# A change to a kernel

A Trainium2 kernel in raw Bass. Each change is traced through the code before it is run; then its result is given, and at the end why.

## The inputs

The reference program's inputs, by name, type and shape:

~~~text
L0_attn_x: float32 [8, 512, 256]
L0_attn_ln_w: float32 [2, 256]
L0_attn_ln_b: float32 [2, 256]
L0_attn_in_proj_w: float32 [2, 1160, 256]
L0_attn_conv_w: float32 [2, 640, 4]
L0_attn_conv_b: float32 [2, 640]
L0_attn_dt_bias: float32 [2, 8]
L0_attn_A_log: float32 [2, 8]
L0_attn_D: float32 [2, 8]
L0_attn_rms_w: float32 [2, 512]
L0_attn_out_proj_w: float32 [2, 256, 512]
L0_ffn_gate_w: float32 [256, 8]
L0_ffn_gate_b: float32 [8]
L0_ffn_w1: float32 [8, 256, 2048]
L0_ffn_b1: float32 [8, 2048]
L0_ffn_w2: float32 [8, 1024, 256]
L0_ffn_b2: float32 [8, 256]
~~~

## The kernel

This version passes the check below. Parts that the changes do not touch are left out, as marked.

~~~python
from contextlib import ExitStack
import concourse.bass as bass
from concourse import mybir
F32 = mybir.dt.float32
F16 = mybir.dt.float16
I32 = mybir.dt.int32
U32 = mybir.dt.uint32
ALU = mybir.AluOpType
ACT = mybir.ActivationFunctionType
AX = mybir.AxisListType
P = 128
NB, T, D = 8, 512, 256
# ... lines 13 to 22 left out
NE, FF = 8, 1024
NF = FF // P
NTOK = NB * T
NTILE = NTOK // P
W1N, W2N = KD * 2 * FF, NF * D
WEX = W1N + W2N
S1, S2 = 16.0, 32.0
SG = 1.0 / S1
# ... lines 31 to 33 left out
WB = 3
NJ = (2 * NTOK) // P + NE - 1
NJ += -NJ % WB
NJT = NJ + WB
LG = NK
CLEAR_STEPS = 10
CLEAR = (NJ - NTILE) // CLEAR_STEPS
assert CLEAR * CLEAR_STEPS == NJ - NTILE
# ... lines 42 to 50 left out
def at_least(eng, sem, count):
    if isinstance(count, int) and count <= 0:
        return
    eng.wait_ge(sem, count)
class Chain:
    def __init__(self, eng, sem, per, unit):
        self.eng, self.sem, self.base, self.per, self.n = eng, sem, per * unit, per, 0
# ... lines 58 to 63 left out
def quarter(n):
    a, b = n * WEX // 4, (n + 1) * WEX // 4
    cuts = [a, W1N, b] if a < W1N < b else [a, b]
    return [(u, v, S1 if v <= W1N else S2) for u, v in zip(cuts, cuts[1:])]
class Step:
    def __init__(self, u, half, layer, parity, fills, half_base, first=False, last=False, s3=False):
        self.u, self.h, self.layer, self.q = u, half, layer, parity
# ... lines 71 to 93 left out
def schedule(eng, body, prologue, epilogue):
    prologue(Step(-1, -1, 0, 1, FIRST, 0))
    body(Step(0, 0, 0, 0, PLAIN, 7, first=True))
    with eng.Fori(0, 3) as i:
# ... lines 98 to 102 left out
    with eng.Fori(0, 2) as i:
# ... lines 104 to 108 left out
def build(nc, x, w_in, conv_w, conv_b, ln_w, ln_b, dt_bias, a_log, d_skip, rms_w, w_out,
# ... lines 110 to 114 left out
    answer = nc.dram_tensor("answer", [NJ * P, D], F32, kind="Internal").ap()
    ctx = ExitStack()
    with ctx:
        def sb(name, shape, dt=F32):
            return ctx.enter_context(nc.sbuf_tensor(name, shape, dt))
        def sem(name):
            return ctx.enter_context(nc.semaphore(name))
# ... lines 122 to 132 left out
        jrow = sb("jrow", [P, NJT])
        jdum = sb("jdum", [P, NJT])
        jrow_i = sb("jrow_i", [P, NJT], I32)
        jdum_i = sb("jdum_i", [P, NJT], I32)
# ... lines 137 to 139 left out
        arena = sb("arena", [P, ARENA])
        def carver():
            at = [0]
            def carve(*shape, dt=F32, peek=False):
                n = 1
                for s in shape:
                    n *= s
                if dt is F16:
                    n //= 2
                ap = arena[:, at[0]:at[0] + n]
                assert at[0] + n <= ARENA, at[0] + n
                if not peek:
                    at[0] += n
                if dt is not F32:
                    ap = ap.bitcast(dt)
                if len(shape) == 2:
                    ap = ap.rearrange("p (a b) -> p a b", a=shape[0])
                elif len(shape) == 3:
                    ap = ap.rearrange("p (a b c) -> p a b c", a=shape[0], b=shape[1])
                elif len(shape) == 4:
                    ap = ap.rearrange("p (a b c d) -> p a b c d", a=shape[0], b=shape[1], c=shape[2])
                return ap
            return carve
        carve = carver()
# ... lines 164 to 191 left out
        wout_raw.append(carve(NCT, D, peek=True))
# ... lines 193 to 206 left out
        g = carve(2, NH, HD)
        ob = carve(2, NK, D)
        x1b = carve(2, NK, D)
        carve = carver()
        w_raw = carve(WEX)
        w_split = carve(2, 2, WEX, dt=F16)
        b1a, b1v = carve(NE, 2 * NF), carve(NE, NF)
        b2a = carve(NE, D)
# ... lines 215 to 221 stand in the diff
        behind, shift = carve(NTILE, NE - 1), carve(NTILE)
        rows_u = carve(NTILE, 2)
        nt, end = carve(NE), carve(NE)
        tcmp = carve(NE, NTILE)
        j128 = carve(NTILE)
        cmp_, cmp_nt = carve(NJT, NE), carve(NJT, NE)
        ej, stj, usedj, tmpj = carve(NJT), carve(NJT), carve(NJT), carve(NJT)
        plan_f = carve(3 * NJT + 2 * NE + WB)
        plan_i = carve(3 * NJT + 2 * NE + WB, dt=I32)
# ... lines 231 to 242 left out
        pa = [ctx.enter_context(nc.psum_tensor(f"pa{i}", [P, T], F32)) for i in range(2)]
        pe_ = [ctx.enter_context(nc.psum_tensor(f"pe{i}", [P, T], F32)) for i in range(2)]
        pt = ctx.enter_context(nc.psum_tensor("pt", [P, T], F32))
        pm = ctx.enter_context(nc.psum_tensor("pm", [P, T], F32))
        py = ctx.enter_context(nc.psum_tensor("py", [P, T], F32))
        pz = ctx.enter_context(nc.psum_tensor("pz", [P, T], F32))
        CBT, BTR, CS = pm[:, 0:P], pm[:, P:P + DS], pm[:, P + DS:P + DS + 3 * NH]
        OUT = pm[:, T - D:T]
# ... lines 251 to 293 left out
        scattered = [sem("scattered0"), sem("scattered1")]
        c_dve1, c_dve2, c_dve3 = sem("c_dve1"), sem("c_dve2"), sem("c_dve3")
        c_act, c_prep, c_pool = sem("c_act"), sem("c_prep"), sem("c_pool")
        hop = sem("hop")
        plan_done = sem("plan_done")
        padded = sem("padded")
        w_raw_in = sem("w_raw_in")
        w_have = sem("w_have")
# ... lines 302 to 308 stand in the diff
        late_w = sem("late_w")
        xq_in = [sem(f"xq_in{i}") for i in range(WB)]
        f_t_full, f_t_free = sem("f_t_full"), sem("f_t_free")
        f_full = [sem(f"f_full{i}") for i in range(4)]
        silu_done = [sem("silu_done0"), sem("silu_done1")]
        act_done = sem("act_done")
        o_full, o_ready = sem("o_full"), sem("o_ready")
        ans_out = [sem(f"ans_out{i}") for i in range(WB)]
        c_plan = sem("c_plan")
        idx_ready = sem("idx_ready")
        x1_back = sem("x1_back")
        low_sum = sem("low_sum")
        got = [sem("got0"), sem("got1")]
        f_sum, f_var, f_rs, f_out = sem("f_sum"), sem("f_var"), sem("f_rs"), sem("f_out")
        f_scale = sem("f_scale")
        cleared = sem("cleared")
        low_rows = sem("low_rows")
        low_got = sem("low_got")
        out_done = [sem("out_done0"), sem("out_done1")]
# ... lines 328 to 334 stand in the diff
            return ap.unsqueeze(2).to_broadcast([ap.shape[0], NH, HD])
        block = ctx.enter_context(nc.Block())
        @block.sync
        def _(sp):
            def turned(v):
                if v == 0:
                    return 1, 1
                return 0, 1 + 6 * v if v <= 10 else 69 + 8 * (v - 11)
            def load_hln(w):
                q = w % 2
                if w >= 2:
                    bank, fills = turned(w - 2)
                    sp.wait_ge(a_full[bank], fills)
                if w < NB:
                    sp.dma_start(hln[:, q], rows(x, w)).then_inc(hln_in[q], 16)
                else:
                    b = min(w - NB, NB - 1)
                    sp.wait_ge(stored[b % 2], 16 * (b // 2 + 1) + 16)
                    sp.dma_start(hln[:, q], rows(h1, b)).then_inc(hln_in[q], 16)
            load_hln(0)
            n_params = [0]
            def param(dst, src):
                sp.dma_start(dst, src).then_inc(params, 16)
# ... lines 358 to 376 left out
            sp.wait_ge(consts, N_CONSTS)
            for s in range(2):
                row = DUMMY + (2 + s) * P
                sp.dma_start(queue[row:row + P, :], zeros[:, :]).then_inc(stored[s], 16)
            for u in range(MAMBA_UNITS + 1):
                q = u % 2
                if u < MAMBA_UNITS:
                    at_least(sp, h_ready, u - 1)
                    if u >= 2:
                        sp.wait_ge(hx_out[q], 16 * (min(u - 2, NB - 2 + q) // 2 + 1))
                    sp.dma_start(hres[:, q], rows(x, u) if u < NB else rows(hx, u - NB)).then_inc(hres_in[q], 16)
                if 1 <= u <= NB:
                    sp.wait_ge(h_ready, u)
                    sp.dma_start(rows(h1, u - 1), ob[:, 1 - q]).then_inc(stored[1 - q], 16)
                    sp.wait_ge(hx_ready, u)
                    sp.dma_start(rows(hx, u - 1), hres[:, 1 - q]).then_inc(hx_out[1 - q], 16)
                if 2 <= u < 2 + CLEAR_STEPS:
                    a, b = NTILE + (u - 2) * CLEAR, NTILE + (u - 1) * CLEAR
                    sp.dma_start(answer[a * P:b * P, :].rearrange("(j p) d -> p j d", p=P),
                                 zeros[:, :].unsqueeze(1).to_broadcast([P, CLEAR, D])).then_inc(cleared, 16)
                if u > NB:
                    b = u - 1 - NB
                    sp.wait_ge(x1_ready, b + 1)
                    sp.dma_start(x1_rows[b * T:(b + 1) * T, :].rearrange("(k p) d -> p k d", p=P),
# ... lines 401 to 403 left out
            sp.wait_ge(plan_done, 1)
            for e in range(NE):
                end_e = sp.value_load(plan_i[0:1, 3 * NJT + e:3 * NJT + e + 1], min_val=0, max_val=NTOK)
                sp.dma_start(queue[bass.ds(end_e + e * QROWS, P), :], zeros[:, :]).then_inc(padded, 16)
            sp.wait_ge(padded, 16 * NE)
            for s in range(2):
                sp.wait_ge(scattered[s], 16 * 2 * NK * (NB // 2) + 16)
                sp.wait_ge(stored[s], 16 * NB + 16)
            def load_rows(i, r):
                row = sp.value_load(plan_i[0:1, bass.ds(WB * i + r, 1)], min_val=0, max_val=DUMMY + (WB - 1) * P)
                sp.dma_start(xq[:, r % WB], queue[bass.ds(row, P), :]).then_inc(xq_in[r % WB], 16)
            sp.wait_ge(cleared, 16 * CLEAR_STEPS)
            for r in range(WB):
                load_rows(0, r)
            sp.dma_start(b1a, b1).then_inc(bias_in, 16)
# ... lines 419 to 428 stand in the diff
                sp.dma_start(out[bass.ds((2 * i + q) * T, T), :].rearrange("(k p) d -> p k d", p=P),
                             fin[:, q]).then_inc(out_done[q], 16)
            with sp.Fori(0, NB // 2) as i:
                for q in range(2):
                    store_out(i, q)
            for q in range(2):
                sp.wait_ge(out_done[q], 16 * (NB // 2))
        @block.tensor
        def _(pe):
            def fill(st, name, product):
                bank, before = st.fill(name)
                at_least(pe, a_free[bank], before)
                product(pa[bank]).then_inc(a_full[bank], 1)
# ... lines 442 to 481 left out
            def s3_fill(st, name):
# ... lines 483 to 491 left out
                elif name == "lg":
                    for n in ("t0", "t1"):
                        bank, before = st.fill(n)
                        pe.wait_ge(a_free[bank], before + 1)
# ... lines 496 to 514 left out
            def chunk_a(c):
# ... lines 516 to 520 left out
                at_least(pe, pt_free, c.use("a"))
# ... lines 522 to 524 left out
                at_least(pe, pm_free, c.use("a"))
# ... lines 526 to 530 left out
                for h in range(2):
                    at_least(pe, e_free, 2 * n - 1 + h)
                    pe.matmul(pe_[h][:, :], tri_gt[:, :],
                              tri_a[:, c.kq, 4 * h:4 * h + 4, :].rearrange("p h t -> p (h t)"),
                              start=True, stop=True).then_inc(seg_full, 1)
            def chunk_z(c):
                pe.wait_ge(z_free, c.u6 + 2 * c.k - 1)
                pe.matmul(pz[:, :], cT[0:DS, c.q, c.k * P:(c.k + 1) * P],
                          state[0:DS, (c.k - 1) % 2].rearrange("p h d -> p (h d)"),
                          start=True, stop=True).then_inc(z_full, 1)
            def chunk_b(c):
# ... lines 542 to 544 left out
                at_least(pe, y_free, n)
# ... lines 546 to 548 left out
                if k < NK - 1:
                    pe.wait_ge(xw_ready, 3 * c.u + k + 1)
                    at_least(pe, z_free, u6 + 2 * k)
                    pe.wait_ge(pm_read, n + 1)
                    pe.matmul(pz[0:DS, :], bs[:, kq, :], xw[:, kq].rearrange("p h d -> p (h d)"),
# ... lines 554 to 598 left out
                do_fills(st, ["ln0", "ln1"] * s1)
                chunk_d(c[3])
                do_fills(st, ["z3"] * s1)
            def prologue(st):
                do_fills(st, FIRST[:-1])
                chunk_a(Chunk(st, NK))
                do_fills(st, FIRST[-1:])
            pe.wait_ge(consts, N_CONSTS)
# ... lines 607 to 637 stand in the diff
                            for n, (hl, x, d) in enumerate(passes):
                                ins = pe.matmul(bank[:, f * P:(f + 1) * P], w_split[:, p, hl, d * 2 * FF + col:d * 2 * FF + col + P],
                                                x[:, r, d, :], start=(n == 0), stop=(n == len(passes) - 1))
                        ins.then_inc(f_full[full], 1)
            def result(i, r, p):
                b = r % WB
                pe.wait_ge(o_ready, WB * i + (r + 1))
                for half in range(2):
                    pe.wait_ge(act_done, 2 * (WB * i + r) + half + 1)
                    passes = [(hl, a, f) for f in range(4 * half, 4 * half + 4) for hl, a in ((0, acth), (0, actl), (1, acth))]
                    for n, (hl, a, f) in enumerate(passes):
                        ins = pe.matmul(py[:, 0:D], a[:, b, f, :], part(p, hl, W1N + f * D, D),
                                        start=(half == 0 and n == 0), stop=(half == 1 and n == len(passes) - 1))
                ins.then_inc(o_full, 1)
# ... lines 652 to 684 stand in the diff
            def wait_fill(st, name):
                bank, before = st.fill(name)
                e.wait_ge(a_full[bank], before + 1)
                return bank, before
            def ln_out(st, name):
                bank, _ = wait_fill(st, name)
                d, ahead = int(name[2]), not (st.u == -1 and len(name) == 3) if isinstance(st.u, int) else True
                w, wq = (st.u + 2, st.q) if ahead else (0, 0)
                e.sem_inc(hop, 1)
                for dst in (uT[:, wq, 0, d, :], uf[:, d, :]):
                    ins = e.activation(dst, pa[bank][:, :], ACT.Identity,
                                       scale=lnw[:, bass.ds(w, 1), d], bias=lnb[:, bass.ds(w, 1), d])
                ins.then_inc(a_free[bank], 1)
            def spread(st, k):
                q, m = (st.q + k // NK) % 2, 4 * st.u + k
                at_least(e, seg_full, 2 * (m - 1))
                if k == NK:
                    e.wait_ge(a_ready, st.u + 2)
                for h in range(NH):
                    ins = e.activation(tri_a[:, k % 2, h], tri_le[:, :], ACT.Copy, scale=a_s[:, q, k % NK, h:h + 1])
                ins.then_inc(tri_ready, 1)
            def conv_first(st, c):
                idx = CONV_ORDER.index(c)
                l, m, mq = st.next_layer, 5 * (st.u + 1) + idx, (1 - st.q + idx) % 2
                bank, _ = wait_fill(st, c)
                at_least(e, xc_done, m - 1)
                ct = int(c[1])
                e.activation(acc[:, mq], pa[bank][:, :], ACT.Identity, scale=cw[:, l, ct, TAPS - 1:TAPS],
                             bias=cb[:, l, ct:ct + 1]).then_inc(acc_init, 1)
            def conv_tanh(st, c):
                idx = CONV_ORDER.index(c)
                mq = (1 - st.q + idx) % 2
                bank, before = st.fill(c)
                e.wait_ge(a_free[bank], before + 1)
                e.activation(th[:, mq], acc[:, mq], ACT.Tanh).then_inc(tanh_ready, 1)
            def z_tanh(st, k):
                bank, _ = wait_fill(st, f"z{k}")
                if k >= 2:
                    b2_, before = st.fill(f"z{k - 2}")
                    e.wait_ge(a_free[b2_], before + 1)
                e.activation(zt[:, k % 2], pa[bank][:, :], ACT.Tanh, scale=0.5 / S1).then_inc(zt_ready, 1)
            def softplus(st):
# ... lines 727 to 730 left out
                e.activation(l1, e1, ACT.Ln, bias=1.0).then_inc(sp_ln, 1)
            def chunk_a(c):
                n, kq = c.n, c.kq
                e.wait_ge(pt_full, c.use("a") + 1)
                at_least(e, xd_ready, n - 1)
                e.activation(xs[:, kq].rearrange("p h d -> p (h d)"), pt[:, :], ACT.Copy).then_inc(pt_free, 1)
                e.wait_ge(pm_full, c.use("a") + 1)
                e.activation(ex[:, kq].rearrange("p s h -> p (s h)"), CS, ACT.Exp)
                e.activation(bs[:, kq], BTR, ACT.Copy).then_inc(pm_read, 1)
                at_least(e, m_done, n - 1)
                for h in range(2):
                    e.wait_ge(seg_full, 2 * n + h + 1)
                    e.activation(decay[:, kq, 4 * h:4 * h + 4].rearrange("p h t -> p (h t)"), pe_[h][:, :],
                                 ACT.Exp).then_inc(e_free, 1)
            def chunk_c(c):
                q, n, kq = c.q, c.n, c.kq
                e.wait_ge(pt_full, c.use("o") + 1)
                e.activation(gT[:, kq, 0].rearrange("p c t -> p (c t)"), pt[:, :], ACT.Copy, scale=SG).then_inc(gh_ready, 1)
                e.wait_ge(g_ready, n + 1)
                at_least(e, ss_ready, n)
                e.activation(junk, g[:, kq].rearrange("p h d -> p (h d)"), ACT.Square,
                             accum_out=ss[:, q, c.k:c.k + 1]).then_inc(ss_ready, 1)
            def chunk_d(c):
# ... lines 754 to 756 left out
                e.activation(ob[:, c.q, c.k, :], OUT, ACT.Copy, scale=1.0 / S2).then_inc(pm_free, 1)
            def x1_out(st, d):
                bank, _ = wait_fill(st, f"t{d}")
                e.activation(x1T[:, d, :], pa[bank][:, :], ACT.Copy).then_inc(a_free[bank], 1)
# ... lines 761 to 763 left out
            def high_parts(n):
                if n == 0:
                    e.wait_ge(w_raw_in, 64)
                for a, b, scale in quarter(n):
                    ins = e.activation(w_split[:, 0, 0, a:b], w_raw[:, a:b], ACT.Copy, scale=scale)
# ... lines 769 to 850 left out
            e.wait_ge(params, 16 * N_PARAMS)
            e.activation(aneg, aneg, ACT.Exp).then_inc(c_prep, 1)
            def high_weights(l):
                e.activation(win[:, l, 0], win_raw[:, l], ACT.Copy, scale=S1).then_inc(high_w, 1)
                e.wait_ge(c_prep, 3 + l)
                e.activation(wout[:, l, 0], wout_raw[l], ACT.Copy).then_inc(high_w, 1)
            high_weights(0)
# ... lines 858 to 880 stand in the diff
            for r in range(WB):
                tile(0, r)
            with e.Fori(1, NJ // WB) as i:
                for r in range(WB):
                    tile(i, r)
            def normalise(i, first):
                for q in range(2):
# ... lines 888 to 892 left out
                    e.sem_inc(hop, 1)
                    for k in range(LG):
                        ins = e.activation(fin[:, q, k], fsum[:, q, k], ACT.Identity, scale=frs[:, q, k:k + 1],
                                           bias=fnb[:, q, k:k + 1])
                    ins.then_inc(f_out, 1)
            normalise(0, True)
            with e.Fori(1, NB // 2) as i:
                normalise(i, False)
        @block.vector
        def _(dve):
            def ln_stats(w, hw, wq):
# ... lines 904 to 908 left out
                dve.sem_inc(hop, 1)
# ... lines 910 to 914 left out
            def ln_apply(w, wq):
                dve.wait_ge(ln_rs, w + 1)
                for k in range(NK):
                    ins = dve.tensor_scalar(hln[:, wq, k, :], hln[:, wq, k, :], mv[:, k, 0:1], rs[:, k:k + 1],
                                            ALU.subtract, ALU.mult)
                ins.then_inc(ln_done, 1)
            def wait_fill(st, name):
                bank, before = st.fill(name)
                dve.wait_ge(a_full[bank], before + 1)
                return bank, before
            def u_low(w, wq, d, bank, fills):
                dve.wait_ge(a_free[bank], fills)
                dve.tensor_tensor(uT[:, wq, 1, d, :], uf[:, d, :], uT[:, wq, 0, d, :], ALU.subtract).then_inc(ul_ready, 1)
            def u_lows(st):
                for d in range(KD):
                    bank, before = st.fill(f"ln{d}")
                    u_low(st.u + 2, st.q, d, bank, before + 1)
            def g_low(c):
                dve.wait_ge(gh_ready, c.n + 1)
                dve.scalar_tensor_tensor(gT[:, c.kq, 1].rearrange("p c t -> p (c t)"), pt[:, :], SG,
                                         gT[:, c.kq, 0].rearrange("p c t -> p (c t)"), ALU.mult,
                                         ALU.subtract).then_inc(pt_free, 1)
            def dt_first(st):
                l, v = st.next_layer, st.u + 1
                bank, _ = wait_fill(st, "dt")
                src = pa[bank][:, 0:NK * NH].rearrange("p (k h) -> p k h", k=NK)
                ins = dve.scalar_tensor_tensor(dtr, src, 1.0 / S1, dtb[:, l].unsqueeze(1).to_broadcast([P, NK, NH]),
# ... lines 942 to 951 left out
            def taps(st, c, ch):
                idx, ct, l = CONV_ORDER.index(c), int(c[1]), st.next_layer
                m, mq = 5 * (st.u + 1) + idx, (1 - st.q + idx) % 2
                bank, _ = st.fill(c)
                dve.wait_ge(acc_init, m + 1)
                for s in range(1, TAPS):
                    ins = dve.scalar_tensor_tensor(acc[:, mq, s:T], pa[bank][:, 0:T - s],
# ... lines 959 to 973 left out
            def z_gate(st, k):
                vq = 1 - st.q
                bank, _ = st.fill(f"z{k}")
                dve.wait_ge(zt_ready, 4 * (st.u + 1) + k + 1)
                dve.scalar_tensor_tensor(zs[:, vq, k, :], zt[:, k % 2], 1.0, pa[bank][:, :], ALU.add,
                                         ALU.mult).then_inc(a_free[bank], 1)
            def end_a(st):
                dve.wait_ge(ss_ready, 4 * st.u)
                dve.tensor_scalar(sve, ss[:, 1 - st.q], 1.0 / (4 * S1 * S1 * DI), EPS, ALU.mult, ALU.add).then_inc(sve_ready, 1)
# ... lines 983 to 998 left out
            def chunk_mix(c):
# ... lines 1000 to 1002 left out
                at_least(dve, y_full, n - 1)
                dve.tensor_tensor(mix[:, kq], decay[:, kq], cbm[:, kq].unsqueeze(1).to_broadcast([P, NH, P]),
                                  ALU.mult).then_inc(m_done, 1)
            def chunk_b1(c):
                if c.k > 0:
                    dve.wait_ge(z_full, c.u6 + 2 * c.k)
                    dve.tensor_tensor(y1[:, c.kq], pz.rearrange("p (h d) -> p h d", h=NH), over_p(ex[:, c.kq, 0]),
                                      ALU.mult).then_inc(z_free, 1)
            def chunk_b2(c):
                n, k, kq = c.n, c.k, c.kq
                dve.wait_ge(y_full, n + 1)
                at_least(dve, g_ready, n - 1)
# ... lines 1015 to 1022 left out
                if k < NK - 1:
                    dve.wait_ge(z_full, c.u6 + 2 * k + 1)
                    new = pz[0:DS].rearrange("p (h d) -> p h d", h=NH)
# ... lines 1026 to 1030 left out
            def s3_stats(st):
# ... lines 1032 to 1037 left out
                dve.sem_inc(hop, 1)
# ... lines 1039 to 1043 left out
            def s3_apply(st):
                wq = 1 - st.q
                dve.wait_ge(r_rs, st.u - NB)
                before = st.h - 1 if wq == 1 else st.h
                dve.wait_ge(stored[wq], 16 * before + 16)
                dve.wait_ge(scattered[wq], 128 * (before - 4) + 16)
                for k in range(NK):
                    ins = dve.tensor_scalar(x1b[:, wq, k, :], ob[:, wq, k, :], rmv[:, k, 0:1], rrs[:, k:k + 1],
                                            ALU.subtract, ALU.mult)
                ins.then_inc(x1_ready, 1)
            def s3_top(st, ch):
                bank, before = wait_fill(st, "lg")
                src = pa[bank][:, 0:NK * NE].rearrange("p (k e) -> p k e", k=NK)
                dve.tensor_tensor(logit, src, gb.unsqueeze(1).to_broadcast([P, NK, NE]), ALU.add).then_inc(a_free[bank], 1)
                dve.wait_ge(a_free[bank], before + 1)
                dve.sem_inc(hop, 1)
# ... lines 1060 to 1062 left out
                dve.sem_inc(hop, 1)
# ... lines 1064 to 1066 left out
                dve.tensor_tensor(gap, top8[:, :, 1], top8[:, :, 0], ALU.subtract).then_inc(gap_ready, 1)
# ... lines 1068 to 1072 left out
            def s3_place(st, ch):
                bank, before = wait_fill(st, "rk")
                wq = 1 - st.q
                rank = pa[bank][:, 0:NK * NE].rearrange("p (k e) -> p k e", k=NK)
                total = pa[bank][:, NK * NE:2 * NK * NE].rearrange("p (k e) -> p k e", k=NK)
# ... lines 1078 to 1085 left out
                dve.wait_ge(a_free[bank], before + 1)
# ... lines 1087 to 1096 left out
                dve.tensor_copy(route[:, bass.ds(NK * (st.u - (NB + 1)), NK), :], pw)
# ... lines 1098 to 1174 left out
            def low_parts(n):
                dve.wait_ge(high0, n + 1)
                for a, b, scale in quarter(n):
                    ins = dve.scalar_tensor_tensor(w_split[:, 0, 1, a:b], w_raw[:, a:b], scale, w_split[:, 0, 0, a:b],
                                                   ALU.mult, ALU.subtract)
                if n == 3:
                    ins.then_inc(w_have, 1)
            def prologue(st):
                ch1 = Chain(dve, c_dve2, S1_LINKS, 0)
                for d in range(KD):
                    bank, before = st.fill(f"ln{d}")
                    u_low(0, 0, d, bank, before + 1)
# ... lines 1187 to 1199 left out
                for d in range(KD):
                    bank, before = st.fill(f"ln{d}n")
                    u_low(1, 1, d, bank, before + 1)
# ... lines 1203 to 1220 left out
            dve.tensor_scalar(cw, cw, 0.5 / S1, None, ALU.mult)
            dve.tensor_scalar(cb, cb, 0.5, None, ALU.mult)
            dve.tensor_scalar(rmsw, rmsw, S2 / (2 * S1 * SG), None, ALU.mult).then_inc(c_prep, 1)
# ... lines 1224 to 1229 left out
            def low_weights(l, done):
                dve.wait_ge(high_w, 2 * l + 1)
                dve.scalar_tensor_tensor(win[:, l, 1], win_raw[:, l], S1, win[:, l, 0], ALU.mult, ALU.subtract)
                dve.wait_ge(high_w, 2 * l + 2)
                dve.tensor_tensor(wout[:, l, 1], wout_raw[l], wout[:, l, 0], ALU.subtract).then_inc(done, 1)
# ... lines 1235 to 1238 left out
            def step(ins):
                at[0] += 1
                ins.then_inc(c_plan, 1)
                dve.wait_ge(c_plan, at[0])
            def cells(ap, n=NJT):
                return ap.unsqueeze(2).to_broadcast([1, n, NE])
            jr, jd = jrow[0:1, :], jdum[0:1, :]
            row_f, e_f = plan_f[0:1, 0:NJT], plan_f[0:1, NJT:2 * NJT]
            par_f, len_f = plan_f[0:1, 2 * NJT:3 * NJT], plan_f[0:1, 3 * NJT:3 * NJT + NE]
# ... lines 1248 to 1253 stand in the diff
            step(dve.tensor_copy(end[0:1, 0:1], nt[0:1, 0:1]))
            for e in range(1, NE):
                step(dve.tensor_tensor(end[0:1, e:e + 1], end[0:1, e - 1:e], nt[0:1, e:e + 1], ALU.add))
            step(dve.tensor_tensor(cmp_[0:1], cells(jr), end[0:1].unsqueeze(1).to_broadcast([1, NJT, NE]), ALU.is_ge))
            dve.tensor_reduce(e_f, cmp_[0:1, :, 0:NE - 1], AX.X, ALU.add)
            dve.tensor_scalar(usedj[0:1], cmp_[0:1, :, NE - 1], -1.0, 1.0, ALU.mult, ALU.add)
            step(dve.tensor_tensor(cmp_nt[0:1], cmp_[0:1], nt[0:1].unsqueeze(1).to_broadcast([1, NJT, NE]), ALU.mult))
            dve.tensor_reduce(stj[0:1], cmp_nt[0:1], AX.X, ALU.add)
# ... lines 1262 to 1272 stand in the diff
            step(dve.scalar_tensor_tensor(tmpj[0:1], e_f, float(QROWS), tmpj[0:1], ALU.mult, ALU.add))
            step(dve.tensor_tensor(tmpj[0:1], tmpj[0:1], jd, ALU.subtract))
            step(dve.tensor_tensor(tmpj[0:1], tmpj[0:1], usedj[0:1], ALU.mult))
            dve.tensor_copy(plan_f[0:1, 3 * NJT + NE:3 * NJT + 2 * NE], end[0:1, :])
            step(dve.tensor_tensor(usedj[0:1, 0:NJ], jrow[0:1, 0:NJ], end[0:1, NE - 2:NE - 1].to_broadcast([1, NJ]),
                                   ALU.is_lt))
            dve.tensor_reduce(plan_f[0:1, 3 * NJT + 2 * NE:], usedj[0:1, 0:NJ].rearrange("p (g r) -> p r g", r=WB),
                              AX.X, ALU.add)
            step(dve.tensor_tensor(row_f, tmpj[0:1], jd, ALU.add))
            dve.tensor_copy(plan_i[0:1, :], plan_f[0:1, :]).then_inc(plan_done, 1)
            step(dve.tensor_scalar(moved, nt[:, 0:NE - 1], float(P), -float(QROWS), ALU.mult, ALU.add))
            for s in range(2):
                step(dve.tensor_tensor(behind, route[:, :, 2 + s].unsqueeze(2).to_broadcast([P, NTILE, NE - 1]),
                                       qbase[:, 1:NE].unsqueeze(1).to_broadcast([P, NTILE, NE - 1]), ALU.is_ge))
                step(dve.tensor_tensor(behind, behind, moved.unsqueeze(1).to_broadcast([P, NTILE, NE - 1]), ALU.mult))
                step(dve.tensor_reduce(shift, behind, AX.X, ALU.add))
                step(dve.tensor_tensor(rows_u[:, :, s], route[:, :, 2 + s], shift, ALU.add))
# ... lines 1290 to 1293 left out
            step(dve.tensor_tensor(rows_lh[:, 1], row1, row2, ALU.max))
            dve.tensor_copy(slot_low, rows_lh[:, 0]).then_inc(low_rows, 1)
            for s, (first, second) in enumerate(((keep, swap), (swap, keep))):
                dve.tensor_tensor(w_part, first, route[:, :, 0], ALU.mult)
                step(dve.tensor_tensor(w_lh[:, :, s], second, route[:, :, 1], ALU.mult))
                step(dve.tensor_tensor(w_lh[:, :, s], w_lh[:, :, s], w_part, ALU.add))
            dve.sem_inc(low_rows, 1)
            dve.sem_inc(o_ready, 1)
            def rows_low(i, r):
# ... lines 1303 to 1327 stand in the diff
                dve.wait_ge(o_full, WB * i + (r + 1))
                if not first:
                    dve.wait_ge(ans_out[b], 16 * i)
                dve.sem_inc(hop, 1)
                dve.scalar_tensor_tensor(yt[:, b], py[:, 0:D], 1.0 / (S1 * S2),
                                         b2a[:, bass.ds(ex_, 1), :].rearrange("p o d -> p (o d)"),
# ... lines 1334 to 1357 stand in the diff
                dve.tensor_copy(slot_c[:, q], rows_lh[:, 1, bass.ds(LG * (2 * i + q), LG)]).then_inc(idx_ready, 1)
            def finish(i, q, ahead):
                ch = Chain(dve, c_fin, 4, 2 * i + q)
                ch.link(dve.tensor_copy(wv[:, q], w_lh[:, bass.ds(LG * (2 * i + q), LG), :]))
                dve.wait_ge(got[q], 16 * LG * (i + 1))
                dve.sem_inc(hop, 1)
                if ahead:
                    slots(i + 1, q)
                for k in range(LG):
                    low = got_low[:, bass.ds(LG * (2 * i + q) + k, 1), :].rearrange("p o d -> p (o d)")
# ... lines 1368 to 1374 left out
                dve.sem_inc(hop, 1)
# ... lines 1376 to 1389 left out
            with dve.Fori(1, NB // 2 - 1) as i:
# ... lines 1391 to 1395 left out
        def _(pool):
# ... lines 1397 to 1408 left out
            pool.iota(jrow_i[:, :], [[1, NJT]], base=0, channel_multiplier=0)
            next_(pool.iota(jdum_i[:, :], [[0, NJT // WB], [P, WB]], base=DUMMY, channel_multiplier=0))
# ... lines 1411 to 1414 left out
            pool.tensor_scalar(qbase[:, :], jrow[:, 0:NE], float(QROWS), 0.0, ALU.mult, ALU.add)
            pool.tensor_scalar(count[:, :], jrow[:, 0:NE], float(QROWS), 0.0, ALU.mult, ALU.add)
# ... lines 1417 to 1424 left out
            pool.sem_inc(consts, 1)
# ... lines 1426 to 1433 left out
            def split(e):
                p = e % 2
                for n in range(4):
                    for a, b, scale in quarter(n):
                        raw, high, low = w_raw[:, a:b], w_split[:, p, 0, a:b], w_split[:, p, 1, a:b]
                        pool.tensor_scalar(high, raw, scale, 0.0, ALU.mult, ALU.add)
                        next_(pool.tensor_scalar(raw, raw, scale, 0.0, ALU.mult, ALU.add))
                        ins = pool.tensor_tensor(low, raw, high, ALU.subtract)
                next_(ins)
                pool.sem_inc(w_have, 1)
# ... lines 1444 to 1456 left out
            def scatter(m, mq, first, end_):
                if first == 0:
                    pool.wait_ge(slot_ready, m + 1)
                    pool.sem_inc(hop, 1)
                for n in range(first, end_):
                    pool.indirect_dma_start(queue, bass.IndirectOffsetOnAxis(ap=slot[:, mq, n:n + 1], axis=0),
# ... lines 1463 to 1466 left out
            def operands(c):
                q, n, k, kq, u6 = c.q, c.n, c.k, c.kq, c.u6
                pool.wait_ge(pt_free, c.use("a") + 1)
                at_least(pool, y_full, n - 1)
                pool.tensor_tensor(dtx[:, kq], xs[:, kq], by_head(dt_s[:, q, k]), ALU.mult).then_inc(dtx_ready, 1)
                if k < NK - 1:
                    pool.wait_ge(wdt_ready, n + 1)
                    at_least(pool, z_full, (u6 + 1) if k == 2 else (u6 - 1 - 2 * k))
                    pool.tensor_tensor(xw[:, kq], xs[:, kq], by_head(wdt[:, kq]), ALU.mult).then_inc(xw_ready, 1)
                at_least(pool, y_free, n - 1)
# ... lines 1477 to 1485 left out
            def gated(c):
                n, k, kq = c.n, c.k, c.kq
                pool.wait_ge(y_free, n + 1)
                at_least(pool, ss_ready, n - 1)
                before = {0: -1, 1: 1, 2: 3, 3: 5}[k]
                if isinstance(c.u, int) and c.u == 0 and k < 2:
                    before = 0
                at_least(pool, pt_free, 8 * c.u + before if before or k >= 2 else 0)
                pool.tensor_tensor(g[:, kq], y2[:, kq], zs[:, c.q, k].rearrange("p (h d) -> p h d", h=NH),
                                   ALU.mult).then_inc(g_ready, 1)
            def body(st):
# ... lines 1497 to 1503 left out
                gated(c[0])
# ... lines 1505 to 1511 left out
                gated(c[1])
# ... lines 1513 to 1517 left out
                gated(c[2])
# ... lines 1519 to 1521 left out
                gated(c[3])
# ... lines 1523 to 1536 left out
            for e in range(1, NE):
# ... lines 1538 to 1545 left out
                if e >= 2:
                    end_e = pool.value_load(plan_i[0:1, 3 * NJT + NE + e - 2:3 * NJT + NE + e - 1], min_val=0, max_val=NJ)
                    pool.wait_ge(o_ready, end_e + 1)
                    pool.sem_inc(hop, 1)
# ... lines 1550 to 1552 left out
            for s in range(WB):
                at = 3 * NJT + 2 * NE + s
                tiles = pool.value_load(plan_i[0:1, at:at + 1], min_val=NTILE // WB, max_val=NJ // WB)
                pool.wait_ge(ans_out[s], 16 * tiles)
                pool.sem_inc(hop, 1)
# ... lines 1558 to 1560 left out
            for t in range(NTILE):
                pool.indirect_dma_start(got_low[:, t, :], None, answer,
                                        bass.IndirectOffsetOnAxis(ap=slot_low[:, t:t + 1], axis=0)
# ... lines 1564 to 1569 left out
            for s in range(WB):
                pool.wait_ge(ans_out[s], 16 * (NJ // WB))
            def gather(i, q, first):
# ... lines 1573 to 1575 left out
                pool.sem_inc(hop, 1)
                for k in range(LG):
                    pool.indirect_dma_start(got_high[:, q, k, :], None, answer,
                                            bass.IndirectOffsetOnAxis(ap=slot_c[:, q, k:k + 1], axis=0)
# ... lines 1580 to 1582 left out
            with pool.Fori(1, NB // 2) as i:
                for q in range(2):
                    gather(i, q, False)
def kernel(**inputs):
# ... lines 1587 to 1592 left out
    def columns(a, tiles):
        a = a.reshape((a.shape[0], tiles, P) + a.shape[2:])
        return _np.moveaxis(a, 2, 0)
    def by_partition(a, tiles):
        return a.reshape(NE, tiles, P, -1).transpose(0, 2, 1, 3).reshape(NE, P, -1)
    laid = {
# ... lines 1599 to 1611 left out
        "w_exp": _np.concatenate([by_partition(get("ffn_w1"), KD), by_partition(get("ffn_w2"), NF)], axis=2),
        "b1": get("ffn_b1").reshape(NE, 2 * NF, P).transpose(2, 0, 1),
# ... lines 1614 to 1625 left out
~~~

## The check

Each version is built for the chip and then run in the instruction-level simulator with its race detector on. The run must end, and the outputs must be finite and agree with the reference within bounds. A version can fail by a data race, a semaphore race, a deadlock, NaN or inf, wrong values, a read of memory that it has not written, or a refusal by the build. The simulator fills memory that was never written with NaN and refuses most reads of bytes that still belong to an earlier tile.

## Change 1, to the kernel above

~~~diff
--- before.py
+++ after.py
@@ -215,7 +215,6 @@
         xq = carve(WB, D)
         xh, xl = carve(WB, KD, P, dt=F16), carve(WB, KD, P, dt=F16)
         sg = carve(2, 4, P)
-        glu = carve(2, 4 * P)
         acth, actl = carve(WB, NF, P, dt=F16), carve(WB, NF, P, dt=F16)
         yt = carve(WB, D)
         cnt, moved = carve(NE), carve(NE - 1)
@@ -302,7 +301,9 @@
         bias_in = sem("bias_in")
         xh_ready, x_done = sem("xh_ready"), sem("x_done")
         high0 = sem("high0")
-        c_glu = sem("c_glu")
+        bias_ready = sem("bias_ready")
+        glu_done = [sem("glu_done0"), sem("glu_done1")]
+        hi_done = [sem("hi_done0"), sem("hi_done1")]
         high_w = sem("high_w")
         uf_ready, ul_ready = sem("uf_ready"), sem("ul_ready")
         gh_ready = sem("gh_ready")
@@ -328,7 +329,7 @@
         c_fin = sem("c_fin")
         N_PARAMS = 16
         N_CONSTS = 1
-        GATE, VALUE = [pe_[0], pe_[1]], [pa[0], pa[1]]
+        GATE, VALUE, GLU = [pe_[0], pe_[1]], [pa[0], pa[1]], [pm, pz]
         def rows(dram, b):
             return dram[b].rearrange("(k p) d -> p k d", p=P)
         def over_p(ap, k=None):
@@ -419,10 +420,12 @@
             sp.dma_start(b2a, b2.unsqueeze(0).to_broadcast([P, NE, D])).then_inc(bias_in, 16)
             with sp.Fori(0, NJ // WB) as i:
                 for r in range(WB):
+                    sp.wait_ge(f_t_full, WB * i + (r + 1))
+                    sp.sem_inc(hop, 1)
+                    load_rows(i + 1, r)
                     sp.wait_ge(o_ready, WB * i + (r + 2))
                     sp.sem_inc(hop, 1)
                     sp.dma_start(answer[bass.ds((WB * i + r) * P, P), :], yt[:, r]).then_inc(ans_out[r], 16)
-                    load_rows(i + 1, r)
             def store_out(i, q):
                 sp.wait_ge(f_out, 2 * i + (q + 1))
                 sp.sem_inc(hop, 1)
@@ -607,31 +610,30 @@
             schedule(pe, body, prologue, lambda st: do_fills(st, ONLY3))
             def part(p, hl, first, n):
                 return w_split[:, bass.ds(p, 1), hl, first:first + n].rearrange("p a b -> p (a b)")
-            def parities(i):
-                v = pe.value_load(plan_i[0:1, bass.ds(i + 2 * NJT, 1)], min_val=0, max_val=15)
-                return [v % 2, (v // 2) % 2, (v // 4) % 2, v // 8], v % 8
+            def experts(i):
+                v = pe.value_load(plan_i[0:1, bass.ds(i + 2 * NJT, 1)], min_val=0, max_val=1023)
+                return [v % 8, (v // 8) % 8, (v // 64) % 8], v // 512
             def turn(i, r):
                 b = r % WB
                 pe.wait_ge(xq_in[b], 16 * (i + (r // WB + 1)))
                 at_least(pe, x_done, WB * i + r)
+                pe.sem_inc(hop, 1)
                 for d in range(KD):
                     ins = pe.transpose(pt[:, d * P:(d + 1) * P], xq[:, b, d * P:(d + 1) * P], ident[:, :])
                 ins.then_inc(f_t_full, 1)
-            def hidden(i, r, p):
+            def hidden(i, r, ex_):
+                turn(i, r + 1)
+                pe.wait_ge(w_have, ex_ + 1)
+                pe.sem_inc(hop, 1)
+                with pe.If(ex_ % 2 < 1):
+                    products(i, r, 0)
+                with pe.Else():
+                    products(i, r, 1)
+            def products(i, r, p):
                 j = WB * i + r
-                pe.wait_ge(x_done, j + 1)
-                pe.sem_inc(hop, 1)
-                with pe.If(p < 1):
-                    products(j, r, 0)
-                with pe.Else():
-                    products(j, r, 1)
-            def products(j, r, p):
                 for half in range(2):
                     for bank, first, full in ((GATE[half], FF, 2 * half), (VALUE[half], 0, 2 * half + 1)):
-                        if full % 2 == 0:
-                            at_least(pe, silu_done[half], j)
-                        else:
-                            at_least(pe, act_done, 2 * j - 1 + half)
+                        at_least(pe, silu_done[half] if full % 2 == 0 else glu_done[half], j)
                         for f in range(4):
                             col = first + (4 * half + f) * P
                             passes = [(hl, x, d) for d in range(KD) for hl, x in ((0, xh), (0, xl), (1, xh))]
@@ -652,33 +654,21 @@
             turn(0, 0)
             pe.wait_ge(plan_done, 1)
             pe.sem_inc(hop, 1)
-            p, _ = parities(0)
+            ex_, _ = experts(0)
             for r in range(WB):
-                hidden(0, r, p[r])
-                turn(0, r + 1)
+                hidden(0, r, ex_[r])
                 if r > 0:
-                    result(0, r - 1, p[r - 1])
-            def tiles(i, p, buffer):
+                    result(0, r - 1, ex_[r - 1] % 2)
+            with pe.Fori(1, NJ // WB) as i:
+                ex_, before = experts(i)
                 for r in range(WB):
-                    if buffer is None:
-                        hidden(i, r, p[r])
+                    hidden(i, r, ex_[r])
+                    if r == 0:
+                        result(i - 1, WB - 1, before)
                     else:
-                        pe.wait_ge(x_done, WB * i + (r + 1))
-                        products(WB * i + r, r, buffer)
-                    turn(i, r + 1)
-                    result(i - 1 if r == 0 else i, (r - 1) % WB, p[(r - 1) % 4])
-            with pe.Fori(1, NJ // WB) as i:
-                p, three = parities(i)
-                with pe.If(three < 1):
-                    tiles(i, p, 0)
-                with pe.Else():
-                    with pe.If(three >= 7):
-                        tiles(i, p, 1)
-                    with pe.Else():
-                        tiles(i, p, None)
-                    pe.sem_inc(hop, 1)
-            p, _ = parities(NJ // WB)
-            result(NJ // WB - 1, WB - 1, p[3])
+                        result(i, r - 1, ex_[r - 1] % 2)
+            _, before = experts(NJ // WB)
+            result(NJ // WB - 1, WB - 1, before)
         @block.scalar
         def _(act_e):
             e = act_e
@@ -858,23 +848,29 @@
             e.wait_ge(prepared, 1)
             schedule(e, body, prologue, epilogue)
             def rows_out(i, r):
-                ex_ = e.value_load(plan_i[0:1, bass.ds(WB * i + (r + NJT), 1)], min_val=0, max_val=NE - 1)
-                e.wait_ge(w_have, ex_ + 1)
                 e.wait_ge(f_t_full, WB * i + (r + 1))
                 e.activation(xh[:, r % WB].rearrange("p d t -> p (d t)"), pt[:, 0:KD * P], ACT.Copy).then_inc(xh_ready, 1)
+            def gate(i, r, half, ex_):
+                j = WB * i + r
+                e.wait_ge(f_full[2 * half], j + 1)
+                at_least(e, glu_done[half], j)
+                e.sem_inc(hop, 1)
+                for f in range(4):
+                    ff = NF + 4 * half + f
+                    ins = e.activation(sg[:, half, f, :], GATE[half][:, f * P:(f + 1) * P], ACT.Silu,
+                                       bias=b1a[:, bass.ds(ex_, 1), ff], scale=1.0 / S1)
+                ins.then_inc(silu_done[half], 1)
+            def high_part(i, r, half):
+                e.wait_ge(glu_done[half], WB * i + (r + 1))
+                e.activation(acth[:, r, 4 * half:4 * half + 4].rearrange("p f t -> p (f t)"), GLU[half][:, :],
+                             ACT.Copy).then_inc(hi_done[half], 1)
             def tile(i, r):
-                j = WB * i + r
                 ex_ = e.value_load(plan_i[0:1, bass.ds(WB * i + (r + NJT), 1)], min_val=0, max_val=NE - 1)
-                for half in range(2):
-                    e.wait_ge(f_full[2 * half], j + 1)
-                    at_least(e, act_done, 2 * j - 1 + half)
-                    e.sem_inc(hop, 1)
-                    for f in range(4):
-                        ff = NF + 4 * half + f
-                        ins = e.activation(sg[:, half, f, :], GATE[half][:, f * P:(f + 1) * P], ACT.Silu,
-                                           bias=b1a[:, bass.ds(ex_, 1), ff], scale=1.0 / S1)
-                    ins.then_inc(silu_done[half], 1)
                 rows_out(i, r + 1)
+                gate(i, r, 0, ex_)
+                high_part(i, r, 0)
+                gate(i, r, 1, ex_)
+                high_part(i, r, 1)
             e.wait_ge(plan_done, 1)
             rows_out(0, 0)
             e.wait_ge(bias_in, 32)
@@ -1248,6 +1244,7 @@
             step(dve.tensor_scalar(j128, jrow[:, 0:NTILE], float(P), None, ALU.mult))
             step(dve.tensor_tensor(cnt, count[:, :], qbase[:, :], ALU.subtract))
             dve.tensor_copy(len_f, cnt[0:1, :])
+            step(dve.tensor_scalar(cnt, cnt, 1.0, None, ALU.max))
             step(dve.tensor_tensor(tcmp, cnt.unsqueeze(2).to_broadcast([P, NE, NTILE]),
                                    j128.unsqueeze(1).to_broadcast([P, NE, NTILE]), ALU.is_gt))
             step(dve.tensor_reduce(nt, tcmp, AX.X, ALU.add))
@@ -1262,11 +1259,12 @@
             step(dve.tensor_tensor(cmp_[0:1], cmp_[0:1], sign[0:1, :].unsqueeze(1).to_broadcast([1, NJT, NE]), ALU.mult))
             step(dve.tensor_reduce(ej[0:1], cmp_[0:1, :, 0:NE - 1], AX.X, ALU.add))
             NG = NJT // WB
-            par, packed = ej[0:1].rearrange("p (g r) -> p g r", r=WB), par_f[:, 0:NG]
-            step(dve.tensor_copy(packed, par[:, :, 0]))
+            number, odd = e_f.rearrange("p (g r) -> p g r", r=WB), ej[0:1].rearrange("p (g r) -> p g r", r=WB)
+            packed = par_f[:, 0:NG]
+            step(dve.tensor_copy(packed, number[:, :, 0]))
             for m in range(1, WB):
-                step(dve.scalar_tensor_tensor(packed, par[:, :, m], float(1 << m), packed, ALU.mult, ALU.add))
-            step(dve.scalar_tensor_tensor(packed[:, 1:NG], par[:, 0:NG - 1, WB - 1], float(1 << WB), packed[:, 1:NG],
+                step(dve.scalar_tensor_tensor(packed, number[:, :, m], float(NE ** m), packed, ALU.mult, ALU.add))
+            step(dve.scalar_tensor_tensor(packed[:, 1:NG], odd[:, 0:NG - 1, WB - 1], float(NE ** WB), packed[:, 1:NG],
                                           ALU.mult, ALU.add))
             step(dve.tensor_tensor(tmpj[0:1], jr, stj[0:1], ALU.subtract))
             step(dve.tensor_scalar(tmpj[0:1], tmpj[0:1], float(P), None, ALU.mult))
@@ -1303,25 +1301,28 @@
                 dve.wait_ge(xh_ready, WB * i + (r + 1))
                 dve.tensor_tensor(xl[:, r % WB].rearrange("p d t -> p (d t)"), pt[:, 0:KD * P],
                                   xh[:, r % WB].rearrange("p d t -> p (d t)"), ALU.subtract).then_inc(x_done, 1)
-            def gated(i, r):
+            def gated(i, r, half, ex_):
                 j = WB * i + r
+                dve.wait_ge(f_full[2 * half + 1], j + 1)
+                dve.wait_ge(silu_done[half], j + 1)
+                dve.sem_inc(hop, 1)
+                for f in range(4):
+                    ff = 4 * half + f
+                    ins = dve.scalar_tensor_tensor(GLU[half][:, f * P:(f + 1) * P], VALUE[half][:, f * P:(f + 1) * P],
+                                                   b1v[:, bass.ds(ex_, 1), ff], sg[:, half, f, :],
+                                                   ALU.add, ALU.mult)
+                ins.then_inc(glu_done[half], 1)
+            def low_part(i, r, half):
+                dve.wait_ge(hi_done[half], WB * i + (r + 1))
+                dve.tensor_tensor(actl[:, r, 4 * half:4 * half + 4].rearrange("p f t -> p (f t)"), GLU[half][:, :],
+                                  acth[:, r, 4 * half:4 * half + 4].rearrange("p f t -> p (f t)"),
+                                  ALU.subtract).then_inc(act_done, 1)
+            def tile(i, r):
+                rows_low(i, r + 1)
                 ex_ = dve.value_load(plan_i[0:1, bass.ds(WB * i + (r + NJT), 1)], min_val=0, max_val=NE - 1)
                 for half in range(2):
-                    dve.wait_ge(f_full[2 * half + 1], j + 1)
-                    dve.wait_ge(silu_done[half], j + 1)
-                    dve.sem_inc(hop, 1)
-                    for f in range(4):
-                        ff = 4 * half + f
-                        ins = dve.scalar_tensor_tensor(glu[:, half, f * P:(f + 1) * P], VALUE[half][:, f * P:(f + 1) * P],
-                                                       b1v[:, bass.ds(ex_, 1), ff], sg[:, half, f, :],
-                                                       ALU.add, ALU.mult)
-                    ins.then_inc(c_glu, 1)
-                    dve.wait_ge(c_glu, 4 * j + 2 * half + 2)
-                    high = acth[:, r, 4 * half:4 * half + 4].rearrange("p f t -> p (f t)")
-                    dve.tensor_copy(high, glu[:, half]).then_inc(c_glu, 1)
-                    dve.wait_ge(c_glu, 4 * j + 2 * half + 3)
-                    dve.tensor_tensor(actl[:, r, 4 * half:4 * half + 4].rearrange("p f t -> p (f t)"), glu[:, half],
-                                      high, ALU.subtract).then_inc(act_done, 1)
+                    gated(i, r, half, ex_)
+                    low_part(i, r, half)
             def result(i, r, first):
                 b = r % WB
                 ex_ = dve.value_load(plan_i[0:1, bass.ds(WB * i + (r + NJT), 1)], min_val=0, max_val=NE - 1)
@@ -1334,24 +1335,20 @@
                                          ALU.mult, ALU.add).then_inc(o_ready, 1)
             rows_low(0, 0)
             dve.wait_ge(bias_in, 32)
-            dve.tensor_scalar(b1v, b1a[:, :, 0:NF], S1, None, ALU.mult).then_inc(c_glu, 1)
-            dve.wait_ge(c_glu, 1)
+            dve.tensor_scalar(b1v, b1a[:, :, 0:NF], S1, None, ALU.mult).then_inc(bias_ready, 1)
+            dve.wait_ge(bias_ready, 1)
             for r in range(WB):
-                gated(0, r)
-                rows_low(0, r + 1)
+                tile(0, r)
                 if r > 0:
                     result(0, r - 1, True)
-            gated(1, 0)
-            rows_low(1, 1)
+            tile(1, 0)
             result(0, WB - 1, True)
             for r in range(1, WB):
-                gated(1, r)
-                rows_low(1, r + 1)
+                tile(1, r)
                 result(1, r - 1, False)
             with dve.Fori(2, NJ // WB) as i:
                 for r in range(WB):
-                    gated(i, r)
-                    rows_low(i, r + 1)
+                    tile(i, r)
                     result(i - 1 if r == 0 else i, (r - 1) % WB, False)
             result(NJ // WB - 1, WB - 1, False)
             def slots(i, q):
~~~

### Trace

1. The hunks, in order.
 - Arena: `glu` (2·4·128 = 1024 words) goes, so `acth`, `actl`, `yt` and every planning buffer sit 1024 words lower.
 - Semaphores: `c_glu` goes. `bias_ready`, `glu_done[2]` and `hi_done[2]` come.
 - `GLU = [pm, pz]`: the gated product moves to two PSUM banks.
 - SP: `load_rows(i + 1, r)` now follows a wait on `f_t_full` and precedes the `o_ready` wait.
 - PE: packed experts replace packed parities, `turn(r + 1)` runs before the products, the `w_have` wait moves here, and the specialised loops go.
 - ACT: `rows_out` loses `w_have`; `gate` and `high_part` are new.
 - DVE plan: `cnt` is clamped to 1, and experts are packed in base 8.
 - DVE tile: `gated` and `low_part`, with `rows_low(i, r + 1)` first.

2. Space and sizes. NJ = 64+7 = 71, rounded to 72; NJT = 75, NG = 25. The arena only shrinks. Four net semaphores are added. The lower addresses matter for planning writes that start before the MoE loop: `cnt` was at word 28096 and is now at 27072, if nothing else is carved between. Could words 27072–28095 still hold `ob` or `x1b` with a DMA in flight? The carving of the first phase and the waits just before the plan are left out, so this stays unproved either way; no printed line shows an overlap.

3. SP. Before reloading `xq[r]`, `f_t_full >= 3i+r+1` is awaited, which the last transpose of tile 3i+r increments. That transpose is the only printed reader of the slot in this loop, so the overwrite is ordered. At the last trip, i = 23, rows 72..74 are loaded (NJT = 75). PE's final `turn(23, 3)` waits for `xq_in[0] >= 16*25 = 400`; slot 0 receives loads for i = 0..24, which is 25. Counts agree, and each slot has one load in flight.

4. PE, removed `pe.wait_ge(x_done, j + 1)`. Who now guards xh and xl of tile j? `hidden` first calls `turn(i, r + 1)`, whose `at_least(pe, x_done, WB * i + r)` with r+1 is j+1. `x_done` is incremented by DVE after `xh_ready`, so both parts are covered, and `pt` has been read by ACT and DVE before it is overwritten. The wait survives under another call.

5. xh reuse. ACT writes slot (j+1)%3 after `f_t_full >= j+2`. That transpose stands behind products(j-1) and products(j-2) on PE; the Trainium skill's TensorE page states that MATMULs complete in program order, so tile j-2's reads are over. xl follows by `xh_ready`.

6. Weights. ACT used to hold everything behind `w_have`. Only PE reads `w_split` in these loops, and it now waits `w_have >= ex_ + 1` itself. For reuse of a parity, Pool waits `o_ready >= end_e + 1` of expert e-2. Does PE deadlock? At first tile j of expert e, PE waits for `w_have` before issuing `result(j - 1)`. Results through j-2 are already issued. Split(e) needs tile end[e-2]-1, which is at most j-2 only if expert e-1 has a tile. The added `ALU.max` with 1.0 gives every expert one. DVE reaches `result(j-2)` after tile(j-1), whose `rows_low(j)` needs only the transpose issued in `hidden(j-1)`. There is no cycle.

7. The clamp. `len_f` is copied from `cnt` before the clamp, an earlier read on the same FIFO engine, so it keeps 0 for an empty expert; SP then writes P zero rows at `e*QROWS`, and the forced tile reads written zeros. With k empty experts the sum is at most 64+(8-k-1)+k = 71, so NJ still suffices. `moved` uses the same `nt`, so row translation agrees.

8. Packing. `packed = n0 + 8*n1 + 64*n2 + 512*odd(previous)`; the maximum is 7+56+448+512 = 1023, matching `max_val`. Decoding by `% 8`, `// 8 % 8`, `// 64 % 8`, `// 512` inverts it. `experts(24)` reads packed index 24 of 25. `e_f` was reduced before later `step` waits, so its read is not stale. Unused tiles get e = 7, valid. `odd` is the same `ej` used before as parity.

9. PSUM gate and value banks. PE waits `silu_done[half] >= j` for GATE and `glu_done[half] >= j` for VALUE: both readers of tile j-1 have completed. For j = 0 no wait is needed: `at_least` skips it. The old `act_done` waits on VALUE are thereby replaced.

10. GLU banks. DVE writes pm, increments `glu_done[0]`; ACT waits j+1, reads pm, increments `hi_done[0]`; DVE's `low_part` waits j+1 and reads pm. For the next tile DVE writes pm after that, so ACT's read is finished. Do ACT and DVE ever collide on the bank? While ACT reads it, DVE stands at `hi_done`. Half 1 is the same in pz. PE uses py, pt, pa and pe_ here, not pm or pz. Earlier mamba readers of pm and pz precede `silu_done` and DVE's own `c_plan` waits.

11. Legality. `gated` takes one PSUM tensor, an SBUF scalar and SBUF `sg`, output fp32 to PSUM; the PSUM page permits 4-byte writes and one PSUM tensor input. `low_part` has PSUM plus SBUF inputs and f16 SBUF output. ACT reads fp32 PSUM into f16 SBUF. All fit.

12. `sg` and `acth` reuse. ACT's `gate` waits `glu_done[half] >= j`, so sg of tile j-1 is consumed. acth slot r was last read by result(j-3); `glu_done >= j+1` follows DVE's `result(j-2)`, which waited `o_full >= j-1`, so that matmul is over. `result` on PE waits `act_done >= 2j+half+1`, now incremented by `low_part` after `hi_done`.

13. Cycle check, tile 0. turn(0,0) → rows_out, rows_low → turn(0,1) → rows_out(1), products → gate0 → gated0 → high_part0 → low_part0 → gate1 and onward. PE half 1 needs nothing from DVE of this tile. Middle tile 30: result(29) waits for DVE tile 29, which precedes it and needs nothing of PE past products(29). Last: `result(23, 2)` with `experts(24)`, DVE's last `result` follows. Every wait has an earlier producer.

14. `b1v` is written, then `bias_ready >= 1` is awaited on DVE before use; the single increment matches.

15. Weighing. No printed line yields a fault. The riskiest new access is the gated product in pm/pz shared by ACT and DVE, closed by `dve.wait_ge(hi_done[half], WB * i + (r + 1))`; the riskiest new wait, `w_have` on PE, is closed by the clamp. What remains open is the downward shift of planning buffers over unseen first-phase storage, which would show as a race. The forecast is a pass.

Verdict before the run: it passes the check (chance of passing: 75 in 100).

### Result

The version failed with a data race.

~~~text
RaceCondition: Single-core race (core 0)
WRITE(arena) without proper synchronization with prior op READ(arena) which is DVE instruction #1591, but this WRITE is only synchronized with DVE instructions through #1590.
Prior Instruction I-11661 : DVE TensorCopy wait:S[c_plan]>=2 out=[dt.float32@arena_set+29436:[[50400, 1], [1, 8]]] in=[dt.float32@arena_set+27072:[[50400, 1], [1, 8]]] 
Current Instruction I-11662 : DVE TensorScalarPtr out=[dt.float32@arena_set+27072:[[50400, 128], [1, 8]]] in=[dt.float32@arena_set+27072:[[50400, 128], [1, 8]], 1] op0=AluOpType.max reverse0=False op1=AluOpType.bypass reverse1=False apply_transpose=False is_tensor_scalar_addr=False is_scalar_tensor_tensor=False is_tensor_tensor_scan=False negate_second_output=False  update:S[c_plan]++1
~~~

## Trying a fix

The message names a write-after-read race inside DVE. Prior instruction I-11661 is `dve.tensor_copy(len_f, cnt[0:1, :])`: it waits for `c_plan` >= 2, reads word 27072 and updates no semaphore. Current instruction I-11662 is the added in-place `ALU.max` on `cnt`, at the same word. It carries no wait, so it is synchronised with DVE only through #1590, while the read is #1591. Step 7's queue order is no completion. Before the change the next write to `cnt` did not exist, so the bare copy was harmless; the added clamp line set the fault off. A repair that keeps the copy and the in-place clamp must make DVE observe the copy's completion before the clamp, while `len_f` keeps the unclamped count. Wrapping the copy in `step` does both. The other printed bare reads in the plan are followed by a `step` before their source is overwritten.

~~~diff
--- before.py
+++ after.py
@@ -1244,5 +1244,5 @@
             step(dve.tensor_scalar(j128, jrow[:, 0:NTILE], float(P), None, ALU.mult))
             step(dve.tensor_tensor(cnt, count[:, :], qbase[:, :], ALU.subtract))
-            dve.tensor_copy(len_f, cnt[0:1, :])
+            step(dve.tensor_copy(len_f, cnt[0:1, :]))
             step(dve.tensor_scalar(cnt, cnt, 1.0, None, ALU.max))
             step(dve.tensor_tensor(tcmp, cnt.unsqueeze(2).to_broadcast([P, NE, NTILE]),
~~~

The copy now increments `c_plan` and DVE waits for that count before issuing the clamp, so the read is complete. `at[0]` shifts every later printed count by itself; only a fixed count on a left-out line could suffer. In the tile loop, the `hi_done` waits of the other half cover each earlier `low_part` read before its GLU bank is rewritten. The lower arena addresses and the untested expert loops could still hide a second fault, but a pass is more likely. Chance of passing: 84 in 100.

The patched version passed the check.

The run bears out that the order of the clamp after the copy's completion was what the check missed; the patched version was not run on a chip. The patch cures the fault with a real order. It gives up only the queueing of the clamp behind an unfinished copy, and keeps every part of the change. No other printed place needs the same mend, and no count on a left-out line was upset by the extra `c_plan` increment.

## Why change 1 failed

The deciding rule comes from the message: place in the DVE queue does not order a write after an earlier read. Before the change nothing printed rewrote `cnt` after the copy; the next instruction only read it.

Harm on a chip is unclear. The Trainium skill's VectorE page measures stale same-engine reads after writes, but that is the other order. The copy reads only eight words and starts first, so damage looks unlikely (not run).

The trace in hindsight. Step 7 stood on the exact pair and closed it wrongly: "an earlier read on the same FIFO engine, so it keeps 0 for an empty expert". Queue order was taken as completion order for a read followed by an in-place write. Step 15's "No printed line yields a fault" is false for the same reason. The printed `step` showed the need: it gives an instruction `then_inc(c_plan, 1)` and waits for the count, and the copy was outside it.

Step 2's address is right. Its open question and step 15's about shifted buffers are not the reported fault, and the patched version keeps that layout and passes.

Step 10 did not check DVE's own read of `pm` in `low_part` against its next write there. It closes: `glu_done[1]` comes from a later DVE instruction, ACT waits for it before `hi_done[1]`, and DVE waits for that.

To carry over. When a change adds a write to a buffer in raw Bass, in place or not, list every earlier reader, those on the same engine included, and find the completion wait or explicit drain that covers each. The wait may be on the reader itself or, for a compute reader, on a later compute instruction of its engine. A read without its own wait that was harmless while its source stayed constant can become one side of a write-after-read race.
